# A change to a kernel

A Trainium2 kernel in raw Bass. Each change is traced through the code before it is run; then its result is given, and at the end why.

## The inputs

From the reference program:

~~~python
kernel_name = 'mk_recurrent_d1_jaxref_r2_0768df'
_drawn_inputs = setup_inputs
def setup_inputs(seed: int=0):
    np.random.seed(seed)
    _w = jnp.asarray
    def _L0_attn_setup():
        import jax, jax.numpy as jnp
        import numpy as np
        B, T, D, R = (8, 1024, 1024, 4)
        key = jax.random.key(seed)
        ks = jax.random.split(key, 9)
        u = jax.random.normal(ks[0], (B, T, D), dtype=jnp.float32)
        a = 3.0 + 0.2 * jax.random.uniform(ks[1], (D,), dtype=jnp.float32)
        b = 0.02 * jax.random.normal(ks[2], (D,), dtype=jnp.float32)
        c = 0.02 * jax.random.normal(ks[3], (D,), dtype=jnp.float32)
        d = 0.02 * jax.random.normal(ks[4], (D,), dtype=jnp.float32)
        gate_w = jax.random.normal(ks[5], (D, D), dtype=jnp.float32) / np.float32(np.sqrt(D))
        gate_b = jnp.zeros((D,), dtype=jnp.float32)
        d_lr_u = 0.02 * jax.random.normal(ks[6], (D, R), dtype=jnp.float32)
        d_lr_v = 0.02 * jax.random.normal(ks[7], (R, D), dtype=jnp.float32)
        return {'u': u, 'a': a, 'b': b, 'c': c, 'd': d, 'gate_w': gate_w, 'gate_b': gate_b, 'd_lr_u': d_lr_u, 'd_lr_v': d_lr_v}
    _L0_attn_in = _L0_attn_setup()
    def _L0_ffn_setup():
        import jax, jax.numpy as jnp
        import numpy as np
        TOP_K = 2
        key = jax.random.key(seed)
        ks = jax.random.split(key, 5)
        B, S, D, INTER, E = (4, 1024, 1024, 1024, 8)
        x = jax.random.normal(ks[0], (B, S, D), dtype=jnp.float32)
        w1 = jax.random.normal(ks[1], (INTER, D), dtype=jnp.float32) * (1.0 / np.sqrt(D))
        w3 = jax.random.normal(ks[2], (INTER, INTER), dtype=jnp.float32) * (1.0 / np.sqrt(INTER))
        w2 = jax.random.normal(ks[3], (D, INTER), dtype=jnp.float32) * (1.0 / np.sqrt(INTER))
        wr = jax.random.normal(ks[4], (E, D), dtype=jnp.float32) * (1.0 / np.sqrt(D))
        return {'x': x, 'w1': w1, 'w3': w3, 'w2': w2, 'wr': wr}
    _L0_ffn_in = _L0_ffn_setup()
    _d = {'L0_attn_u': _L0_attn_in['u'], 'L0_attn_a': _L0_attn_in['a'], 'L0_attn_b': _L0_attn_in['b'], 'L0_attn_c': _L0_attn_in['c'], 'L0_attn_d': _L0_attn_in['d'], 'L0_attn_gate_w': _L0_attn_in['gate_w'], 'L0_attn_gate_b': _L0_attn_in['gate_b'], 'L0_attn_d_lr_u': _L0_attn_in['d_lr_u'], 'L0_attn_d_lr_v': _L0_attn_in['d_lr_v'], 'L0_ffn_w1': _L0_ffn_in['w1'], 'L0_ffn_w3': _L0_ffn_in['w3'], 'L0_ffn_w2': _L0_ffn_in['w2'], 'L0_ffn_wr': _L0_ffn_in['wr']}
    _x0 = _d['L0_attn_u']
    _d['L0_attn_u'] = jax.random.normal(jax.random.fold_in(jax.random.key(seed), 1), (4, 1024, 1024), dtype=_x0.dtype)
    del _x0
    return _d
def setup_inputs(seed=0):
    import zlib
    import numpy as np
    out = dict(_drawn_inputs(seed))
    spreads = {'L0_attn_gate_b': (0.0, 0.8)}
    factors = {'L0_attn_a': 8.0,
     'L0_attn_b': 8.0,
     'L0_attn_c': 8.0,
     'L0_attn_gate_w': 4.385,
     'L0_attn_d_lr_u': 8.0,
     'L0_attn_d_lr_v': 8.0,
     'L0_ffn_w1': 7.842,
     'L0_ffn_w3': 2.955,
     'L0_ffn_wr': 8.0}
    for name, (base, spread) in spreads.items():
        noise = np.random.default_rng([zlib.crc32(name.encode()), seed]).standard_normal(out[name].shape)
        drawn = base * np.exp(spread * noise) if base else spread * noise
        out[name] = jnp.asarray(drawn.astype(out[name].dtype))
    for name, factor in factors.items():
        out[name] = (out[name] * factor).astype(out[name].dtype)
    return out
~~~

## The kernel

This version passes the check below. Parts that the changes do not touch are left out, as marked.

~~~python
from contextlib import ExitStack
import concourse.bass as bass
from concourse import mybir
P = 128
D = 1024
KT = D // P
TOK = 4096
SEQ = 1024
UT = 1024
HT = 512
E = 8
RANK = 4
EPS = 1e-5
Q = 32
NQ = P // Q
QC = D // NQ
NU = 4
GATE = 4
L2 = 5
NN = L2 + NU
# ... lines 21 to 24 left out
JOBS = [(u, r) for u in (2, 3, 0, 1) for r in range(KT)] + [("wr", 0)]
# ... lines 26 to 42 left out
PLACE = (
    dict(a=(0, None), c=(1, None), h0=(2, None), l0=(3, None), h1=(4, None), l1=(5, None), b=(6, None), d=(7, None),
         f=(8, None), h3=(2, 0), l3=(3, 0), h2=(4, 1), l2=(5, 1), h4=(8, "T4"), h5=(3, 2), o=(6, "T1"), h6=(5, 3)),
    dict(a=(2, 2), c=(4, 3), b=(8, 4), h0=(1, 4), l0=(6, ("o", 0)), h1=(3, 5), l1=(0, 5), d=(5, 6), f=(7, 6), h2=(1, 7),
         h3=(6, 7), h4=(3, 8), h5=(0, 8), h6=(1, 9), o=(6, 10)),
# ... lines 48 to 55 left out
    dict(a=(1, 38), c=(6, 38), h0=(7, 39), l0=(8, 39), b=(4, 40), d=(3, 40), h1=(0, 41), l1=(2, 41), f=(5, ("p", 5)),
         p=(7, 42), h2=(8, 42), h3=(0, 43), h4=(2, 43), h5=(8, 44), h6=(5, 44)),
    dict(a=(0, 45), c=(4, 45), h0=(2, 46), l0=(6, 46), b=(8, 47), d=(1, 47), h1=(5, 48), l1=(3, 48), f=(7, ("p", 6)),
         p=(2, 49), h2=(6, 49), h3=(5, 50), h4=(3, 50), h5=(6, 51), h6=(7, 51)),
    dict(a=(5, 52), c=(8, 52), h0=(3, 53), l0=(4, 53), b=(6, 54), d=(0, 54), h1=(7, 55), l1=(1, 55), f=(2, ("p", 7)),
# ... lines 61 to 66 stand in the diff
        self.seen = {}
    def wait_ge(self, sem, value):
        if value > self.seen.get(id(sem), 0):
            self.seen[id(sem)] = value
            self.eng.wait_ge(sem, value)
def counts(*names):
    return {name: k + 1 for k, name in enumerate(names)}
# ... lines 74 to 88 left out
    return 0 if n < GATE else 1 if n == GATE else 2
TILES = [(n, p, j) for n in range(NN) for p in range(7) for j in range(4)]
# ... lines 91 to 112 stand in the diff
        for b in "acbd" if n else "bd":
            q = PLACE[n][b][0]
            loaded[q] += 1
            loads[(n, b)] = (q, 16 * loaded[q])
    wloads = {(w, p): 16 * (w + (p == 4)) for w in (1, 2) for p in (0, 1, 2, 3, 4, 6)}
    wloads |= {(0, p): 16 for p in (4, 5)}
    bank, before_in_bank = {}, {}
# ... lines 120 to 132 left out
    with ExitStack() as ctx:
        def sb(name, shape, dt=F32):
            return ctx.enter_context(nc.sbuf_tensor(name, shape, dt))
        def ps(name, shape):
            return ctx.enter_context(nc.psum_tensor(name, shape, F32))
        def sem(name):
            return ctx.enter_context(nc.semaphore(name))
        def both(name):
            with nc.sbuf_tensor(name + "f", [P, 4, HT], F32) as f:
                pass
            return f, sb(name + "r", [P, 4, HT], F32R)
        with nc.sbuf_tensor("w2f", [P, KT, D], F32) as w2f:
# ... lines 145 to 147 left out
        for q in range(PLACES):
            if q == TAIL:
                with nc.sbuf_tensor("tail", [P, 4, HT], F32) as tail:
# ... lines 151 to 153 left out
        u3 = sb("u3", [P, 4, HT])
        rows = sb("rows", [P, 2, D])
        bcs = [sb(f"bc{h}", [P, 2, HT]) for h in range(2)]
# ... lines 157 to 163 stand in the diff
        nm = sb("nm", [P, 1])
        acs = sb("acs", [P, 2 * NU, 2, 4])
        ws = sb("ws", [P, KT])
# ... lines 167 to 178 left out
        def w_f(p, part):
            return W[p][part][0][:, :, :]
        def w_r(p, part):
            return W[p][part][1][:, :, :]
        def w_from(w, p):
            return {0: w_f(2, 1), 1: w_f(6, 1), 2: w_f(6, 0)}.get(p, w_f(p, 1)) if w == 0 else w_f(p, 1)
# ... lines 185 to 188 left out
        ones = lg[:, P:2 * P]
# ... lines 190 to 195 left out
        tag = routes[:, 960:992]
        Gt, Gi, pr = piece(st0, 128, KT, E), piece(st0, 192, KT, E), piece(st0, 256, KT, RANK)
# ... lines 198 to 205 stand in the diff
        lgp = [ps(f"lgp{i}", [P, HT]) for i in range(2)]
        spare = ps("spare", [P, HT])
        acc = [lgp[1], spare]
        s_row = [sem(f"s_row{i}") for i in range(2)]
# ... lines 210 to 216 stand in the diff
        s_ln = sem("s_ln")
        s_dv = sem("s_dv")
        s_hi = sem("s_hi")
        s_lo = sem("s_lo")
        s_t = sem("s_t")
        s_x0 = {b: [sem(f"s_x0{b}{k}") for k in range(PIECES[b])] for b in "ac"}
        s_w0 = {b: [sem(f"s_w0{b}{k}") for k in range(PIECES[b])] for b in "ac"}
        s_xh0 = sem("s_xh0")
# ... lines 225 to 230 stand in the diff
        s_sws = sem("s_sws")
        s_swl = sem("s_swl")
        s_fd = sem("s_fd")
        s_fs = sem("s_fs")
        s_mm = sem("s_mm")
# ... lines 236 to 244 left out
        s_ph = sem("s_ph")
# ... lines 246 to 257 left out
        s_one = sem("s_one")
# ... lines 259 to 264 left out
        s_x8 = sem("s_x8")
        s_oz = sem("s_oz")
        s_ft = sem("s_ft")
        s_fm = sem("s_fm")
        s_fe = sem("s_fe")
        s_fin = sem("s_fin")
# ... lines 271 to 276 stand in the diff
            on.wait_ge(s_row[q % 2], 16 * (q // 2 + 1))
        def job_done(on, q):
            on.wait_ge(s_st2, q + 1)
        def part(v, b, k):
            m = 4 // PIECES[b]
            return v[:, k * m:(k + 1) * m, :]
        def xf(n, name):
            return X[PLACE[n][name][0]][0][:, :, :]
        def xr(n, name):
            return X[PLACE[n][name][0]][1][:, :, :]
# ... lines 287 to 290 left out
        def vacated(on, n, name):
            was = PLACE[n][name][1]
            if was is None:
                return
            if was == "T4":
                on.wait_ge(s_t, TS[(0, 4)])
                on.wait_ge(s_hi, HI[(0, 2)])
                on.wait_ge(s_lo, LO[(0, 2)])
            elif was == "T1":
                on.wait_ge(s_t, TS[(0, 1)])
                on.wait_ge(s_lq, LQ[(0, "b")])
            elif isinstance(was, tuple):
                for j in range(4):
                    c_gone(on, was[1], 4 if was[0] == "o" else 1, j)
            else:
                on.wait_ge(s_mm, done(was))
        def raw_in(on, n, b):
            if n == 0 and b in "ac":
                for s in s_x0[b]:
                    on.wait_ge(s, 16)
            elif RAW <= n < GATE:
                on.wait_ge(s_ln, LN[(n, b)])
            elif n in FOLDED:
                on.wait_ge(s_fs, FOLD[(n, b)])
            else:
                loaded_in(on, n, b)
# ... lines 317 to 319 left out
        def x_in(on, n, i):
            on.wait_ge(s_lo, LO[(n, i)])
        def w_in(on, w, i):
# ... lines 323 to 328 stand in the diff
            on.wait_ge(s_xo0, PART[(b, k)])
            on.wait_ge(s_wo0, PART[(b, k)])
# ... lines 331 to 353 left out
        def c_gone(on, n, i, j):
# ... lines 355 to 363 left out
            else:
                on.wait_ge(s_ph, PH[(n, i)])
        def bank_free(on, n, i, j):
            was = before_in_bank[(n, i, j)]
            if was is None:
                return
            if was[1] < 2:
                on.wait_ge(s_pa, pa(*was))
            elif was[:2] == (0, 3):
                on.wait_ge(s_p3, was[2] + 1)
# ... lines 374 to 387 stand in the diff
        fb_user = {}
        for t, b in bank.items():
# ... lines 390 to 392 left out
        def _(eng):
            on = Waits(eng)
            def row(q):
                if q >= 2:
                    job_done(on, q - 2)
                of, r = JOBS[q]
# ... lines 399 to 412 left out
            def first_block(b, k):
                src = xa[k] if b == "a" else part(xT[BATCH[0], 1, 0], b, k)
                eng.dma_start(part(xf(0, b), b, k), src).then_inc(s_x0[b][k], 16)
            def first_weights(b, k):
                src = w11[k] if b == "a" else part(wB[0, 0, 1], b, k)
                eng.dma_start(part(w_from(0, "ac".index(b)), b, k), src).then_inc(s_w0[b][k], 16)
            def weights(w, p, o, k):
                if w:
                    on.wait_ge(s_mm, done(7 * ((GATE, L2)[w - 1] - 1) + p))
                eng.dma_start(w_f(p, 1), wB[w, o - 1, k - 1]).then_inc(s_wl[p], 16)
# ... lines 423 to 480 left out
            for t in range(4, len(TILES)):
# ... lines 482 to 542 left out
                    save(save_at[(n, p, j)])
                if n == NN - 1:
# ... lines 545 to 551 stand in the diff
                            eng.dma_start(w2f[:, 4 * r:4 * r + 4, :],
                                          w2T.rearrange("(k p) n -> p k n", p=P)[:, 4 * r:4 * r + 4, :]).then_inc(s_w2, 16)
                    if at == (3, 2):
                        on.wait_ge(s_oz, 1)
# ... lines 556 to 579 stand in the diff
                count[0] += 1
                ins.then_inc(s_po, 1)
                on.wait_ge(s_po, count[0])
# ... lines 583 to 589 left out
            on.wait_ge(s_ln, LN[(GATE - 1, "d")])
# ... lines 591 to 597 stand in the diff
            count = [0]
            def link(ins):
# ... lines 600 to 606 stand in the diff
                of, r = JOBS[q]
                buf = job_buf(q)
                if of == "w1":
                    eng.activation(buf, buf, ACT.Copy, accum_out=ws[:, r:r + 1]).then_inc(s_st2, 1)
                    return
                if of == "wr":
                    eng.activation(buf[0:E, :], buf[0:E, :], ACT.Copy, accum_out=wrs[0:E, :]).then_inc(s_st2, 1)
# ... lines 614 to 618 left out
            def first_block(b, k):
                on.wait_ge(s_x0[b][k], 16)
                eng.activation(part(xr(0, "h" + "01"[b == "c"]), b, k), part(xf(0, b), b, k), ACT.Copy).then_inc(s_xh0, 1)
# ... lines 622 to 628 stand in the diff
            def high(n, i):
                vacated(on, n, f"h{i}")
                if i in (0, 1, 6):
                    raw_in(on, n, x_from(n, i))
                else:
                    on.wait_ge(s_t, TS[(n, {2: 2, 3: 3, 4: 4, 5: 1}[i])])
                eng.activation(xr(n, f"h{i}"), xf(n, x_from(n, i)), ACT.Copy).then_inc(s_hi, 1)
            def weights(w, p):
                if p in (0, 1, 4):
                    on.wait_ge(s_wl[p], wloads[(w, p)])
                else:
                    on.wait_ge(s_s, SS[(w, {5: 1, 2: 2, 3: 3, 6: 4}[p])])
                if (w, p) == (0, 6):
                    on.wait_ge(s_wo, WO[(0, 2)])
                eng.activation(w_r(p, 0), w_from(w, p), ACT.Copy).then_inc(s_wh, 1)
# ... lines 644 to 675 left out
            def store(n, i, j):
                if n < GATE and i in OUT_OF:
                    c_ready(on, n, i, j)
                    o, h = OUT_OF[i]
                    eng.dma_start(H_d[n, o, h, :, j, :], c_buf(n, i, j)).then_inc(
                        s_ss[j] if i == 6 else s_sg[j] if i == 4 else s_su[j], 16)
# ... lines 682 to 692 stand in the diff
                if t > 4:
# ... lines 694 to 710 stand in the diff
                        weights(0, 5)
                    if at == (4, 0):
                        weights(0, 6)
# ... lines 714 to 775 left out
            evict(NN - 1, 6, 3)
# ... lines 777 to 784 stand in the diff
            def three(o, sh, sl_, mh, ml, first, last):
                eng.matmul(o, sh, mh, start=first, stop=False, skip_group_check=True)
# ... lines 787 to 810 stand in the diff
                wh, wl = w_r(i, 0), w_r(i, 1)
# ... lines 812 to 819 stand in the diff
                    else:
                        ins = three(o, xh[:, k, js], xl[:, k, js], wh[:, k, :], wl[:, k, :], first, last)
                ins.then_inc(s_mm, 1)
            def logits(n, b):
                kh, h = BLK[b]
                on.wait_ge(s_cst, 16)
                raw_in(on, n, b)
                if n and kh == 0:
                    on.wait_ge(s_rt, 2 * n + h - 1)
                for k in range(4):
                    for q in range(NQ):
                        ins = eng.matmul(lgp[h][Q * q:Q * (q + 1), 0:P].rearrange("p (j i) -> p j i", i=Q),
                                         wr32[:, 4 * kh + k, :], in_group(xf(n, b)[:, k, :], q),
                                         start=(kh == 0 and k == 0), stop=(kh == 1 and k == 3))
                ins.then_inc(s_lq, 1)
            def aggregate(n, i, of):
                o, h = OUT_OF[i]
                on.wait_ge(s_pz, 2)
                on.wait_ge(s_rt, 2 * NU)
                u = SOURCE[n]
                for j in of:
                    c_ready(on, n, i, j)
                    for q in range(NQ):
                        ins = eng.matmul(acc[o][Q * q:Q * (q + 1), 0:P].rearrange("p (k i) -> p k i", i=Q),
# ... lines 844 to 876 stand in the diff
                    on.wait_ge(s_um, 1)
                    on.wait_ge(s_one, 1)
                    on.wait_ge(s_rt, 2 * NU)
                    eng.matmul(lgp[0][:, 0:RANK], ones, prs[:, :], start=True, stop=True).then_inc(s_at, 1)
# ... lines 881 to 896 stand in the diff
            count = [0]
            def link(ins):
                count[0] += 1
                ins.then_inc(s_dv, 1)
                on.wait_ge(s_dv, count[0])
            def tt(o, a, b, op):
                return eng.tensor_tensor(o, a, b, op)
            def stats_turned(s):
                on.wait_ge(s_mv, MV[s])
                on.wait_ge(s_po, 3)
                if MV[s] > 1:
                    on.wait_ge(s_mvd, 16 * NQ * (MV[s] - 1))
                eng.transpose(mvs[:, :], mvu[:, s, :]).then_inc(s_mvs, 1)
            def first_block(b, k):
                on.wait_ge(s_xh0, PART[(b, k)])
                h = "01"[b == "c"]
                tt(part(xr(0, "l" + h), b, k), part(xf(0, b), b, k), part(xr(0, "h" + h), b, k).bitcast(F32),
# ... lines 914 to 922 stand in the diff
                on.wait_ge(s_bc[h], 16 * BACK[h][n])
                mean, rstd = (bcs[h][:, r, :].unsqueeze(1).to_broadcast([P, 4, HT]) for r in range(2))
                link(tt(xf(n, b), xf(n, b), mean, ALU.subtract))
                tt(xf(n, b), xf(n, b), rstd, ALU.mult).then_inc(s_ln, 1)
            def fold(n, b):
# ... lines 928 to 933 left out
                for j in range(4):
                    o = 4 * kh + j
                    ins = eng.scalar_tensor_tensor(v[:, j, :], mean, ws[:, o:o + 1], v[:, j, :], ALU.mult, ALU.subtract)
                link(ins)
                tt(v, v, rstd, ALU.mult).then_inc(s_fd, 1)
            def low(n, i):
                on.wait_ge(s_hi, HI[(n, i)])
# ... lines 941 to 949 stand in the diff
                    raw_in(on, n, "d")
                    if n < GATE:
                        on.wait_ge(s_lq, LQ[(n, "d")])
                    if n == RAW:
                        on.wait_ge(s_xs[3], 16)
                tt(xr(n, lo_place(n, i)), xf(n, x_from(n, i)), xr(n, f"h{i}").bitcast(F32), ALU.subtract).then_inc(s_lo, 1)
            def x_sum(n, k):
# ... lines 957 to 970 stand in the diff
                    raw_in(on, n, "b")
                    if aside:
                        vacated(on, n, "f")
                    elif n:
                        on.wait_ge(s_hi, HI[(n, 0)])
                        on.wait_ge(s_lo, LO[(n, 0)])
                    else:
                        on.wait_ge(s_xo0, PART[("a", 3)])
                        on.wait_ge(s_t, TS[(0, 2)])
                    if n < GATE and not aside:
                        on.wait_ge(s_lq, LQ[(n, "a")])
                    tt(f if aside else a, b, a, ALU.subtract).then_inc(s_t, 1)
# ... lines 983 to 1002 left out
                else:
                    raw_in(on, n, "c")
                    on.wait_ge(s_t, TS[(n, 2)])
                    if n:
                        on.wait_ge(s_hi, HI[(n, 1)])
                        on.wait_ge(s_lo, LO[(n, 1)])
                    else:
                        on.wait_ge(s_xo0, PART[("c", 1)])
# ... lines 1011 to 1014 left out
                    tt(c, c, a if aside else f, ALU.subtract).then_inc(s_t, 1)
            def w_sum(w, k):
                def lo_of(p):
# ... lines 1018 to 1024 stand in the diff
                        for p in (3, 4):
                            on.wait_ge(s_wl[p], wloads[(w, p)])
# ... lines 1027 to 1041 stand in the diff
                        on.wait_ge(s_s, SS[(w, 3)])
                    tt(w_from(w, 2), lo_of(5), lo_of(2), ALU.subtract).then_inc(s_s, 1)
                else:
                    on.wait_ge(s_s, SS[(w, 2)])
                    if w == 0:
                        on.wait_ge(s_wo0, PART[("c", 1)])
                    else:
                        on.wait_ge(s_wl[6], wloads[(w, 6)])
                    tt(lo_of(6), lo_of(6), w_from(w, 2), ALU.subtract).then_inc(s_s, 1)
            def low_weights(w, p):
                on.wait_ge(s_wh, WH[(w, p)])
                if p == 2:
                    on.wait_ge(s_s, SS[(w, 4 if w else 2)])
                elif p == 5:
                    on.wait_ge(s_s, SS[(w, 2)])
                elif p == 4:
                    on.wait_ge(s_s, SS[(w, 1)])
                tt(w_r(p, 1), w_from(w, p), w_r(p, 0).bitcast(F32), ALU.subtract).then_inc(s_wo, 1)
# ... lines 1060 to 1095 left out
            def gated(i, j):
# ... lines 1097 to 1103 left out
                ins = eng.scalar_tensor_tensor(buf, buf, 1.0, xt[:, k % 4, :], ALU.add, ALU.mult,
                                               accum_out=us[:, h, e:e + 1])
                if h == 0 and j == 3:
                    link(ins)
                    ins = eng.tensor_scalar(ug8[:, 4 * o:4 * o + 4, :], first8, 0.5, None, ALU.mult)
# ... lines 1109 to 1115 left out
            def logits_normalized():
# ... lines 1117 to 1119 left out
                for s in range(2 * RAW):
                    of = L[:, 4 * s:4 * s + 4, :]
# ... lines 1122 to 1128 left out
            def two_greatest():
# ... lines 1130 to 1132 left out
                of = L[:, :, :]
                for r in range(2):
# ... lines 1135 to 1139 left out
                    if r == 0:
                        link(eng.scalar_tensor_tensor(rest, chosen[0], -3.0e38, of, ALU.mult, ALU.add))
                        of = rest
# ... lines 1143 to 1185 left out
                on.wait_ge(s_y, 1)
                eng.transpose(yt[:, :, :].rearrange("p k e -> p (k e)"), y[:, :, :].rearrange("p k e -> p (k e)")).then_inc(s_yt, 1)
# ... lines 1188 to 1211 stand in the diff
                    if at == (2, 0):
                        w_sum(0, 2)
                        low(0, 2)
                    if at == (2, 1):
                        low_weights(0, 2)
# ... lines 1217 to 1235 stand in the diff
                        low(0, 6)
                    if at == (5, 0):
# ... lines 1238 to 1245 left out
                if n == GATE and t - 2 >= 4 * 7 * GATE and tile_of(t - 2)[1] in OUT_OF:
                    gated(*tile_of(t - 2)[1:])
                if n == L2 and at in ((0, 0), (0, 1)):
                    gated(6, 2 + j)
# ... lines 1250 to 1258 stand in the diff
                if n > L2 and at == (0, 1):
                    low(n, 1)
# ... lines 1261 to 1326 left out
                if n == L2:
                    if at == (1, 2):
# ... lines 1329 to 1337 stand in the diff
            on.wait_ge(s_ye, 16 * NQ * NQ)
            link(tt(fin, gate8, y8, ALU.mult))
            tt(fin, fin, x8, ALU.add).then_inc(s_fin, 1)
# ... lines 1341 to 1369 left out
~~~

## The check

Each version is built for the chip and then run in the instruction-level simulator with its race detector on. The run must end, and the outputs must be finite and agree with the reference within bounds. A version can fail by a data race, a semaphore race, a deadlock, NaN or inf, wrong values, a read of memory that it has not written, or a refusal by the build. The simulator fills memory that was never written with NaN and refuses most reads of bytes that still belong to an earlier tile.

## Change 1, to the kernel above

~~~diff
--- before.py
+++ after.py
@@ -61,6 +61,7 @@
          p=(3, 56), h2=(4, 56), h3=(7, 57), h4=(1, 57), h5=(4, 58), h6=(2, 58)),
 )
 TAIL, TAIL_AFTER = 7, 59
+ROW_OF = tuple(Q * q + (0 if q % 2 else Q - E) for q in range(NQ))
 class Waits:
     def __init__(self, eng):
         self.eng = eng
@@ -91,22 +92,23 @@
 def tile_of(t):
     n, p, j = TILES[t]
     return n, order(n)[p], j
-HI = counts(*((0, i) for i in (3, 2, 4, 5, 6)), *((n, i) for n in range(1, NN) for i in range(7)))
+HI = counts(*((0, i) for i in (2, 4, 5, 6)), *((n, i) for n in range(1, NN) for i in range(7)))
 LO = HI
-TS = counts(*((0, k) for k in (3, 2, 4, 1)), *((n, k) for n in range(1, NN) for k in (1, 2, 4, 3)))
-SS = counts(*((0, k) for k in (3, 1, 2, 4)), *((w, k) for w in (1, 2) for k in (1, 3, 2, 4)))
-WH = counts(*((0, p) for p in (3, 2, 4, 5, 6)), *((1, p) for p in range(5)), (2, 0), (1, 5), (2, 1), (1, 6),
+TS = counts(*((0, k) for k in (2, 4, 1)), *((n, k) for n in range(1, NN) for k in (1, 2, 4, 3)))
+SS = counts(*((0, k) for k in (1, 2, 4)), *((w, k) for w in (1, 2) for k in (1, 3, 2, 4)))
+WH = counts(*((0, p) for p in (4, 2, 5, 6)), *((1, p) for p in range(5)), (2, 0), (1, 5), (2, 1), (1, 6),
             *((2, p) for p in range(2, 7)))
-WO = counts(*((0, p) for p in (3, 2, 4, 5, 6)), *((w, p) for w in (1, 2) for p in range(7)))
+WO = counts(*((0, p) for p in (2, 4, 5, 6)), *((w, p) for w in (1, 2) for p in range(7)))
 LN = counts(*((n, b) for n in range(RAW, GATE) for b in "acbd"))
 LQ = counts(*((n, b) for n in range(GATE) for b in "acbd"))
 FOLD = counts(*((n, b) for n in FOLDED for b in "acbd"))
-PH = counts(*((n, i) for n in range(L2, NN) for i in (1, 4, 5, 6)))
+PH = counts(*((n, i) for n in range(L2, NN - 1) for i in (1, 4, 5, 6)), *((NN - 1, i) for i in (4, 5, 1, 6)))
 GX = counts(*((i, j) for i in OUT_OF for j in range(4)))
 MV = counts(*(2 * u + h for u in (2, 3, 0, 1) for h in range(2)))
 BACK = (counts(*range(RAW, GATE)), counts(*range(RAW, GATE), *((n, h) for n in FOLDED for h in range(2))))
 PIECES = {"a": 4, "c": 2}
 PART = counts(*((b, k) for b in "ac" for k in range(PIECES[b])))
+HALVES = (slice(0, 2), slice(2, 4))
 def program(nc, x, xT, xa, wB, w11, w1, wr, w2T, small, out):
     loads, loaded = {}, [0] * PLACES
     for n in range(NN):
@@ -157,7 +159,6 @@
         cst = sb("cst", [P, CN])
         L = sb("L", [P, TOK // P, E])
         lg = sb("lg", [P, KT * Q])
-        ident = sb("ident", [P, P])
         mhalf = sb("mhalf", [P, 4])
         iota = sb("iota", [P, E])
         mvu = sb("mvu", [P, 2 * NU, Q])
@@ -198,8 +199,8 @@
         xt = rows[:, :, :].rearrange("p a n -> p (a n)").rearrange("p (t n) -> p t n", n=HT)
         wr32 = cst[:, CW:CW + KT * Q].rearrange("p (k e) -> p k e", e=Q)
         tb = tail[:, :, :].rearrange("p a n -> p (a n)")
-        o32 = tb[:, 0:KT * Q].rearrange("p (k e) -> p k e", e=Q)
-        y8, x8, fin = tb[:, 256:512], tb[:, 512:768], tb[:, 768:1024]
+        o32 = [tb[:, c + Q:c + 5 * Q] for c in (0, 5 * Q)]
+        y8, x8, fin = tb[:, 512:768], tb[:, 768:1024], tb[:, 1024:1280]
         gate8 = u3[:, 0, 0:QC]
         yt = lg[:, 0:KT * Q].rearrange("p (k e) -> p k e", e=Q)
         main = [ps(f"main{i}", [P, HT]) for i in range(BANKS)]
@@ -210,7 +211,6 @@
         s_pl = [sem(f"s_pl{i}") for i in range(PLACES)]
         s_wl = [sem(f"s_wl{i}") for i in range(7)]
         s_cst = sem("s_cst")
-        s_id = sem("s_id")
         s_po = sem("s_po")
         s_pz = sem("s_pz")
         s_xs = [sem(f"s_xs{b}") for b in "acbd"]
@@ -225,6 +225,13 @@
         s_xo0 = sem("s_xo0")
         s_wh0 = sem("s_wh0")
         s_wo0 = sem("s_wo0")
+        s_wc = sem("s_wc")
+        s_td = sem("s_td")
+        s_hq = sem("s_hq")
+        s_lz = sem("s_lz")
+        s_sd = sem("s_sd")
+        s_wq = sem("s_wq")
+        s_wz = sem("s_wz")
         s_wh = sem("s_wh")
         s_wo = sem("s_wo")
         s_s = sem("s_s")
@@ -271,6 +278,7 @@
         s_cp = sem("s_cp")
         s_out = sem("s_out")
         rows8 = [slice(Q * q, Q * q + E) for q in range(NQ)]
+        last8 = [slice(r, r + E) for r in ROW_OF]
         def job_buf(q):
             return rows[:, q % 2, :]
         def job_loaded(on, q):
@@ -323,6 +331,8 @@
             if w == 0 and i < 2:
                 b = "ac"[i]
                 on.wait_ge(s_wo0, PART[(b, PIECES[b] - 1)])
+            elif w == 0 and i == 3:
+                on.wait_ge(s_wz, 2)
             else:
                 on.wait_ge(s_wo, WO[(w, i)])
         def part_in(on, b, k):
@@ -374,14 +384,14 @@
             else:
                 on.wait_ge(s_pv, pv(*was))
         job_at = {at: q for q, at in enumerate(
-            [(0, *at) for at in ((2, 1), (2, 3), (3, 0), (3, 1), (3, 3), (4, 0), (4, 2), (5, 0), (6, 0), (6, 2))]
-            + [(1, *at) for at in ((0, 1), (0, 3), (1, 2), (2, 2), (3, 2), (4, 1), (5, 1), (6, 0), (6, 2))]
-            + [(2, *at) for at in ((0, 1), (0, 3), (1, 2), (2, 2), (3, 0), (3, 2), (4, 1), (5, 1), (6, 0), (6, 2))]
+            [(0, *at) for at in ((3, 3), (4, 1), (4, 3), (5, 0), (5, 2), (6, 0), (6, 1), (6, 3))]
+            + [(1, *at) for at in ((0, 1), (0, 3), (1, 2), (2, 1), (2, 3), (3, 2), (4, 1), (5, 1), (6, 0), (6, 2))]
+            + [(2, *at) for at in ((0, 1), (0, 3), (1, 2), (2, 1), (2, 3), (3, 0), (3, 2), (4, 1), (5, 1), (6, 0), (6, 2))]
             + [(3, *at) for at in ((0, 1), (0, 3), (1, 1), (1, 3), (2, 2), (3, 0), (3, 2), (4, 1), (5, 0), (5, 2), (6, 0),
                                    (6, 2))])}
-        turned_at = {(0, 4, 0): 4, (0, 6, 0): 5, (2, 1, 3): 6, (2, 5, 1): 7, (3, 1, 3): 0, (3, 2, 3): 1, (3, 3, 3): 2,
+        turned_at = {(0, 6, 0): 4, (1, 1, 1): 5, (2, 1, 3): 6, (2, 5, 1): 7, (3, 1, 3): 0, (3, 2, 3): 1, (3, 3, 3): 2,
                      (3, 5, 1): 3}
-        back_at = {(0, 4, 1): (2, 0), (0, 6, 1): (2, 1), (2, 2, 0): (3, 0), (2, 5, 2): (3, 1)}
+        back_at = {(0, 6, 1): (2, 0), (1, 1, 2): (2, 1), (2, 2, 0): (3, 0), (2, 5, 2): (3, 1)}
         save_at = {(1, 4, 3): "a", (1, 5, 2): "c", (2, 0, 1): "b", (2, 1, 0): "d"}
         ending = [bank[(NN - 1, 6, j)] for j in range(4)]
         FB = [b for b in range(BANKS) if b not in ending][0]
@@ -545,7 +555,7 @@
                     if at == (3, 0):
                         on.wait_ge(s_oz, 1)
                         for q in range(NQ):
-                            eng.dma_start(x8[rows8[q], :], x[0:E, q * QC:(q + 1) * QC]).then_inc(s_x8, 16)
+                            eng.dma_start(x8[last8[q], :], x[0:E, q * QC:(q + 1) * QC]).then_inc(s_x8, 16)
                     if at == (3, 1):
                         on.wait_ge(s_mm, done(7 * (NN - 1) + 1))
                         for r in range(2):
@@ -556,24 +566,19 @@
                         on.wait_ge(s_yt, 1)
                         for q in range(NQ):
                             for g in range(NQ):
-                                eng.dma_start(y8[rows8[q], :].rearrange("e (k c) -> e k c", c=P)[:, :, Q * g:Q * (g + 1)],
+                                eng.dma_start(y8[last8[q], :].rearrange("e (k c) -> e k c", c=P)[:, :, Q * g:Q * (g + 1)],
                                               yt[rows8[g], 2 * q:2 * q + 2, :]).then_inc(s_ye, 16)
             on.wait_ge(s_fin, 1)
-            for q in range(NQ // 2):
-                eng.dma_start(out[0:E, q * QC:(q + 1) * QC], fin[rows8[q], :]).then_inc(s_out, 16)
+            eng.dma_start(out[0:E, 0:2 * QC].rearrange("e (q c) -> q e c", c=QC),
+                          fin[ROW_OF[0]:ROW_OF[0] + 2 * E, :]).then_inc(s_out, 16)
             on.wait_ge(s_cp, 16 * (TOK // P))
-            on.wait_ge(s_out, 16 * NQ)
+            on.wait_ge(s_out, 16 * 2)
         @block.gpsimd
         def _(eng):
             on = Waits(eng)
-            eng.memset(ident[:, :], 0.0).then_inc(s_po, 1)
             eng.memset(mhalf[:, :], -0.5).then_inc(s_po, 1)
-            on.wait_ge(s_po, 2)
-            eng.affine_select(out=ident[:, :], in_=ident[:, :], compare_op=ALU.not_equal, fill=1.0,
-                              base=0, pattern=[[-1, P]], channel_multiplier=1).then_inc(s_id, 1)
             eng.iota(iota[:, :], pattern=[[-1, E]], base=E, channel_multiplier=0,
-                     allow_small_or_imprecise_dtypes=True).then_inc(s_id, 1)
-            eng.memset(ones, 1.0).then_inc(s_one, 1)
+                     allow_small_or_imprecise_dtypes=True).then_inc(s_po, 1)
             eng.memset(mvu[:, :, 8:Q], 0.0).then_inc(s_po, 1)
             count = [3]
             def link(ins):
@@ -591,7 +596,7 @@
             eng.memset(Pz, 0.0).then_inc(s_pz, 1)
             eng.memset(y[:, :, E:Q], 0.0).then_inc(s_y, 1)
             on.wait_ge(s_mm, done(TAIL_AFTER))
-            eng.memset(tb[:, 0:D], 0.0).then_inc(s_oz, 1)
+            eng.memset(tb[:, 0:D + QC], 0.0).then_inc(s_oz, 1)
         @block.scalar
         def _(eng):
             on = Waits(eng)
@@ -600,7 +605,7 @@
                 count[0] += 1
                 ins.then_inc(s_ac, 1)
                 on.wait_ge(s_ac, count[0])
-            on.wait_ge(s_po, 2)
+            on.wait_ge(s_po, 1)
             eng.activation(nm[:, :], mhalf[:, 0:1], ACT.Silu)
             def row_sums(q):
                 job_loaded(on, q)
@@ -622,7 +627,20 @@
             def first_weights(b, k):
                 p = "ac".index(b)
                 on.wait_ge(s_w0[b][k], 16)
+                if (b, k) == ("a", 0):
+                    eng.activation(w_r(0, 0)[:, 0, 0:2 * P], w_from(0, 0)[:, 0, 0:2 * P], ACT.Copy).then_inc(s_wc, 1)
+                    eng.activation(w_r(0, 0)[:, 0, 2 * P:HT], w_from(0, 0)[:, 0, 2 * P:HT], ACT.Copy).then_inc(s_wh0, 1)
+                    return
                 eng.activation(part(w_r(p, 0), b, k), part(w_from(0, p), b, k), ACT.Copy).then_inc(s_wh0, 1)
+            def high3(e):
+                vacated(on, 0, "h3")
+                on.wait_ge(s_td, e + 1)
+                of = HALVES[e]
+                eng.activation(xr(0, "h3")[:, of, :], xf(0, "f")[:, of, :], ACT.Copy).then_inc(s_hq, 1)
+            def weights3(e):
+                on.wait_ge(s_sd, e + 1)
+                of = HALVES[e]
+                eng.activation(w_r(3, 0)[:, of, :], w_f(3, 1)[:, of, :], ACT.Copy).then_inc(s_wq, 1)
             def activated(n, b):
                 on.wait_ge(s_fd, FOLD[(n, b)])
                 eng.activation(xf(n, b), xf(n, b), ACT.Silu, scale=-1.0).then_inc(s_fs, 1)
@@ -682,11 +700,16 @@
             for k in range(PIECES["a"]):
                 first_block("a", k)
                 first_weights("a", k)
-            for k in range(PIECES["c"]):
-                first_block("c", k)
-                first_weights("c", k)
+            first_block("c", 0)
+            first_weights("c", 0)
+            first_block("c", 1)
             for j in range(4):
                 evict(0, 0, j)
+            first_weights("c", 1)
+            for e in range(2):
+                weights3(e)
+            for e in range(2):
+                high3(e)
             for t in range(4, len(TILES)):
                 n, p, j = TILES[t]
                 at, m = (p, j), n + 1
@@ -694,17 +717,12 @@
                     evict(*tile_of(t - 1))
                     store(*tile_of(t - 2))
                 if n == 0:
-                    if at == (1, 0):
-                        weights(0, 3)
-                    if at == (1, 3):
-                        high(0, 3)
                     if at == (2, 0):
+                        weights(0, 4)
                         high(0, 2)
                         weights(0, 2)
                     if at == (2, 2):
                         high(0, 4)
-                    if at == (3, 0):
-                        weights(0, 4)
                     if at == (3, 1):
                         high(0, 5)
                     if at == (3, 3):
@@ -777,8 +795,8 @@
             on.wait_ge(s_fm, 1)
             eng.activation(gate8, main[FB][:, 0:QC], ACT.Silu).then_inc(s_fe, 1)
             on.wait_ge(s_fin, 1)
-            for q in range(NQ // 2, NQ):
-                eng.dma_start(out[0:E, q * QC:(q + 1) * QC], fin[rows8[q], :]).then_inc(s_out, 16)
+            eng.dma_start(out[0:E, 2 * QC:4 * QC].rearrange("e (q c) -> q e c", c=QC),
+                          fin[ROW_OF[2]:ROW_OF[2] + 2 * E, :]).then_inc(s_out, 16)
         @block.tensor
         def _(eng):
             on = Waits(eng)
@@ -787,24 +805,50 @@
                 eng.matmul(o, sh, ml, start=False, stop=False, skip_group_check=True)
                 return eng.matmul(o, sl_, mh, start=False, stop=last, skip_group_check=True)
             def warm(idle, times):
-                on.wait_ge(s_id, 1)
+                on.wait_ge(s_one, 1)
                 for q in range(times):
-                    eng.transpose(idle[:, q % 4 * P:(q % 4 + 1) * P], ident[:, :], ident[:, :])
+                    eng.matmul(idle[:, q % 4 * P:(q % 4 + 1) * P], ones, ones, start=True, stop=True)
             def first_product(k):
-                part_in(on, "a", k)
                 xh, xl = xr(0, "h0"), xr(0, "l0")
                 wh, wl = w_r(0, 0), w_r(0, 1)
+                out_of = [main[bank[(0, 0, j)]][:, :] for j in range(4)]
+                js = [slice(j * P, (j + 1) * P) for j in range(4)]
+                if k == 0:
+                    on.wait_ge(s_xh0, PART[("a", 0)])
+                    for j in range(4):
+                        if j < 2:
+                            on.wait_ge(s_wc, 1)
+                        else:
+                            on.wait_ge(s_wh0, PART[("a", 0)])
+                        eng.matmul(out_of[j], wh[:, k, js[j]], xh[:, k, :], start=True, stop=False, skip_group_check=True)
+                    on.wait_ge(s_xo0, PART[("a", 0)])
+                    for j in range(4):
+                        eng.matmul(out_of[j], wh[:, k, js[j]], xl[:, k, :], start=False, stop=False, skip_group_check=True)
+                    on.wait_ge(s_wo0, PART[("a", 0)])
+                    for j in range(4):
+                        eng.matmul(out_of[j], wl[:, k, js[j]], xh[:, k, :], start=False, stop=False, skip_group_check=True)
+                    return
+                part_in(on, "a", k)
                 for j in range(4):
+                    ins = three(out_of[j], wh[:, k, js[j]], wl[:, k, js[j]], xh[:, k, :], xl[:, k, :], False, False)
+                    if k == 3:
+                        ins.then_inc(s_mm, 1)
+            def second_product(k):
+                xh, xl = xr(0, "h1"), xr(0, "l1")
+                wh, wl = w_r(1, 0), w_r(1, 1)
+                part_in(on, "c", k * PIECES["c"] // 4)
+                for j in range(4):
+                    bank_free(on, 0, 1, j)
                     js = slice(j * P, (j + 1) * P)
-                    ins = three(main[bank[(0, 0, j)]][:, :], wh[:, k, js], wl[:, k, js], xh[:, k, :], xl[:, k, :],
-                                k == 0, False)
+                    ins = three(main[bank[(0, 1, j)]][:, :], wh[:, k, js], wl[:, k, js], xh[:, k, :], xl[:, k, :],
+                                False, k == 3)
                     if k == 3:
                         ins.then_inc(s_mm, 1)
             def product(n, i, j):
                 w = layer_of(n)
                 o = main[bank[(n, i, j)]][:, :]
                 bank_free(on, n, i, j)
-                if (n, i) != (0, 1):
+                if (n, i) != (0, 3):
                     w_in(on, w, i)
                     x_in(on, n, i)
                 xh, xl = xr(n, f"h{i}"), xr(n, lo_place(n, i))
@@ -812,8 +856,9 @@
                 js = slice(j * P, (j + 1) * P)
                 begins, ends = (i in [c[e] for c in chains(n)] for e in (0, -1))
                 for k in range(4):
-                    if (n, i) == (0, 1):
-                        part_in(on, "c", k * PIECES["c"] // 4)
+                    if (n, i) == (0, 3):
+                        on.wait_ge(s_wz, k // 2 + 1)
+                        on.wait_ge(s_lz, k // 2 + 1)
                     first, last = begins and k == 0, ends and k == 3
                     if n < L2:
                         ins = three(o, wh[:, k, js], wl[:, k, js], xh[:, k, :], xl[:, k, :], first, last)
@@ -844,33 +889,31 @@
                                          Pz[:, 8 * u + 4 * h + j, :], in_group(c_buf(n, i, j), q),
                                          start=(n == L2 and h == 0 and j == 0), stop=(n == NN - 1 and h == 1 and j == 3))
                 return ins
-            def last_product(r, of):
+            def last_product(o):
                 on.wait_ge(s_w2, 32)
-                on.wait_ge(s_ft, 1 + r // 2)
+                on.wait_ge(s_ft, 2 - o)
                 on.wait_ge(s_pv, pv(*fb_user[FB]))
-                for k in of:
+                for k in range(4 * o, 4 * o + 4):
                     for q in range(NQ):
-                        ins = eng.matmul(main[FB][Q * q:Q * (q + 1), 0:QC], o32[:, k, :], w2f[:, k, q * QC:(q + 1) * QC],
+                        c = Q * (k + 1 + k // 4) - (ROW_OF[q] - Q * q)
+                        ins = eng.matmul(main[FB][Q * q:Q * (q + 1), 0:QC], tb[:, c:c + Q], w2f[:, k, q * QC:(q + 1) * QC],
                                          start=(k == 4), stop=(k == 3))
                 return ins
-            warm(spare, 18)
+            warm(spare, 16)
             for k in range(4):
                 first_product(k)
-            for t in range(4, len(TILES)):
+            for k in range(4):
+                second_product(k)
+            for t in range(7, len(TILES)):
                 n, p, j = TILES[t]
                 at = (p, j)
-                product(*tile_of(t))
+                if (n, p) != (0, 1):
+                    product(*tile_of(t))
                 if n == 0:
                     if at == (1, 3):
                         for b in "acbd":
                             logits(0, b)
-                if n == 1 and at == (0, 1):
-                    logits(1, "a")
-                    logits(1, "c")
-                if n == 1 and at == (1, 1):
-                    logits(1, "b")
-                    logits(1, "d")
-                if n in (2, 3) and at == (0, 3):
+                if n in (1, 2, 3) and at == (0, 3):
                     for b in "acbd":
                         logits(n, b)
                 if n == L2 and at == (3, 2):
@@ -881,16 +924,10 @@
                 if n > L2 and at == (0, 1):
                     for i in (1, 4, 5, 6):
                         aggregate(n - 1, i, range(4)).then_inc(s_ph, 1)
-                if n == NN - 1 and at == (5, 1):
-                    for i in (1, 4):
-                        aggregate(n, i, range(4)).then_inc(s_ph, 1)
-                if n == NN - 1 and at == (6, 1):
-                    aggregate(n, 5, range(4)).then_inc(s_ph, 1)
-            aggregate(NN - 1, 6, range(3))
-            last_product(0, (4, 5))
-            aggregate(NN - 1, 6, range(3, 4)).then_inc(s_ph, 1)
-            last_product(1, (6, 7))
-            last_product(2, range(4)).then_inc(s_fm, 1)
+            for i in (4, 5, 1, 6):
+                aggregate(NN - 1, i, range(4)).then_inc(s_ph, 1)
+            last_product(1)
+            last_product(0).then_inc(s_fm, 1)
         @block.vector
         def _(eng):
             on = Waits(eng)
@@ -914,9 +951,32 @@
                    ALU.subtract).then_inc(s_xo0, 1)
             def first_weights(b, k):
                 on.wait_ge(s_wh0, PART[(b, k)])
+                if (b, k) == ("a", 0):
+                    on.wait_ge(s_wc, 1)
                 p = "ac".index(b)
                 tt(part(w_r(p, 1), b, k), part(w_from(0, p), b, k), part(w_r(p, 0), b, k).bitcast(F32),
                    ALU.subtract).then_inc(s_wo0, 1)
+            def difference(e):
+                for b in "bd":
+                    raw_in(on, 0, b)
+                of = HALVES[e]
+                tt(xf(0, "f")[:, of, :], xf(0, "d")[:, of, :], xf(0, "b")[:, of, :], ALU.subtract).then_inc(s_td, 1)
+            def low3(e):
+                on.wait_ge(s_hq, e + 1)
+                vacated(on, 0, "l3")
+                of = HALVES[e]
+                tt(xr(0, "l3")[:, of, :], xf(0, "f")[:, of, :], xr(0, "h3")[:, of, :].bitcast(F32),
+                   ALU.subtract).then_inc(s_lz, 1)
+            def weights_difference(e):
+                for s in s_w0["a"]:
+                    on.wait_ge(s, 16)
+                on.wait_ge(s_wl[5], wloads[(0, 5)])
+                of = HALVES[e]
+                tt(w_f(3, 1)[:, of, :], w_f(2, 1)[:, of, :], w_f(5, 1)[:, of, :], ALU.subtract).then_inc(s_sd, 1)
+            def low_weights3(e):
+                on.wait_ge(s_wq, e + 1)
+                of = HALVES[e]
+                tt(w_r(3, 1)[:, of, :], w_f(3, 1)[:, of, :], w_r(3, 0)[:, of, :].bitcast(F32), ALU.subtract).then_inc(s_wz, 1)
             def normalize(n, b):
                 h = BLK[b][1]
                 loaded_in(on, n, b)
@@ -941,9 +1001,9 @@
                 if i < 2:
                     vacated(on, n, f"l{i}")
                     raw_in(on, n, x_from(n, i))
-                elif n == 0 and i in (2, 3):
-                    vacated(on, 0, f"l{i}")
-                    on.wait_ge(s_t, TS[(0, i)])
+                elif (n, i) == (0, 2):
+                    vacated(on, 0, "l2")
+                    on.wait_ge(s_t, TS[(0, 2)])
                 elif i != 6:
                     on.wait_ge(s_t, TS[(n, {2: 4, 3: 3, 4: 4, 5: 1}[i])])
                 else:
@@ -957,14 +1017,10 @@
                 a, b, c, d = (xf(n, q) for q in "abcd")
                 f = xf(n, "f")
                 aside = 1 < n < GATE
-                if (n, k) == (0, 3):
-                    raw_in(on, 0, "b")
-                    raw_in(on, 0, "d")
-                    tt(f, d, b, ALU.subtract).then_inc(s_t, 1)
-                elif (n, k) == (0, 2):
+                if (n, k) == (0, 2):
                     raw_in(on, 0, "a")
-                    on.wait_ge(s_hi, HI[(0, 3)])
-                    on.wait_ge(s_lo, LO[(0, 3)])
+                    on.wait_ge(s_hq, 2)
+                    on.wait_ge(s_lz, 2)
                     tt(f, f, a, ALU.add).then_inc(s_t, 1)
                 elif k == 1:
                     raw_in(on, n, "a")
@@ -1018,7 +1074,7 @@
                     return w_f(p, 1)
                 if k == 1:
                     if w == 0:
-                        on.wait_ge(s_s, SS[(0, 3)])
+                        on.wait_ge(s_sd, 2)
                         on.wait_ge(s_wl[4], wloads[(0, 4)])
                         tt(lo_of(5), lo_of(5), lo_of(4), ALU.add).then_inc(s_s, 1)
                     else:
@@ -1027,15 +1083,9 @@
                         on.wait_ge(s_mm, done(7 * ((GATE, L2)[w - 1] - 1) + 5))
                         tt(lo_of(5), lo_of(3), lo_of(4), ALU.add).then_inc(s_s, 1)
                 elif k == 3:
-                    if w == 0:
-                        for s in s_w0["a"]:
-                            on.wait_ge(s, 16)
-                        on.wait_ge(s_wl[5], wloads[(0, 5)])
-                        tt(lo_of(3), lo_of(2), lo_of(5), ALU.subtract).then_inc(s_s, 1)
-                    else:
-                        on.wait_ge(s_wl[2], wloads[(w, 2)])
-                        on.wait_ge(s_s, SS[(w, 1)])
-                        tt(lo_of(3), lo_of(2), lo_of(3), ALU.subtract).then_inc(s_s, 1)
+                    on.wait_ge(s_wl[2], wloads[(w, 2)])
+                    on.wait_ge(s_s, SS[(w, 1)])
+                    tt(lo_of(3), lo_of(2), lo_of(3), ALU.subtract).then_inc(s_s, 1)
                 elif k == 2:
                     on.wait_ge(s_s, SS[(w, 1)])
                     if w:
@@ -1188,24 +1238,29 @@
             def aggregate_turned(o):
                 on.wait_ge(s_ph, PH[(NN - 1, 5 if o else 6)])
                 on.wait_ge(s_oz, 1)
-                eng.transpose(o32[:, 4 * o:4 * o + 4, :].rearrange("p k e -> p (k e)"), acc[o][:, 0:P]).then_inc(s_ft, 1)
-            for b in "ac":
-                for k in range(PIECES[b]):
-                    first_block(b, k)
-                    first_weights(b, k)
-            w_sum(0, 3)
+                eng.transpose(o32[o], acc[o][:, 0:P]).then_inc(s_ft, 1)
+            eng.memset(ones, 1.0).then_inc(s_one, 1)
+            for k in range(PIECES["a"]):
+                first_block("a", k)
+                first_weights("a", k)
+            first_block("c", 0)
+            first_weights("c", 0)
+            first_block("c", 1)
+            weights_difference(0)
+            first_weights("c", 1)
+            weights_difference(1)
+            for e in range(2):
+                low_weights3(e)
+            for e in range(2):
+                difference(e)
+            for e in range(2):
+                low3(e)
             for t in range(4, len(TILES)):
                 n, p, j = TILES[t]
                 at, m = (p, j), n + 1
                 if t > 4:
                     evict(*tile_of(t - 1))
                 if n == 0:
-                    if at == (1, 0):
-                        low_weights(0, 3)
-                    if at == (1, 1):
-                        x_sum(0, 3)
-                    if at == (1, 2):
-                        low(0, 3)
                     if at == (1, 3):
                         x_sum(0, 2)
                         w_sum(0, 1)
@@ -1217,19 +1272,20 @@
                     if at == (2, 2):
                         x_sum(0, 4)
                     if at == (2, 3):
+                        low(0, 4)
+                    if at == (3, 0):
+                        low_weights(0, 4)
+                    if at == (3, 1):
                         x_sum(0, 1)
-                    if at == (3, 0):
+                    if at == (3, 2):
                         w_sum(0, 4)
-                        low(0, 4)
-                    if at == (3, 1):
-                        low_weights(0, 4)
                     if at == (3, 3):
                         low(0, 5)
                     if at == (4, 0):
+                        low_weights(0, 5)
                         for q in range(4):
                             upper(q)
                         logits_turned(0)
-                        low_weights(0, 5)
                     if at == (4, 2):
                         low_weights(0, 6)
                     if at == (4, 3):
@@ -1250,9 +1306,9 @@
                 if n == GATE - 1 and at == (4, 1):
                     logits_normalized()
                 if n in (1, 2, 3):
-                    if at == ((2, 0) if n == 1 else (1, 3)):
+                    if at == (1, 3):
                         logits_turned(2 * n)
-                    if at == ((4, 0) if n == 1 else (3, 0)):
+                    if at == (3, 0):
                         logits_turned(2 * n + 1)
                 if n in FOLDED and at == (0, 0):
                     fold(n, "d")
@@ -1329,9 +1385,8 @@
                         mean_of_gated()
                     if at == (5, 2):
                         attention()
-                if n == NN - 1 and at == (6, 2):
-                    aggregate_turned(1)
             evict(NN - 1, 6, 3)
+            aggregate_turned(1)
             aggregate_turned(0)
             on.wait_ge(s_x8, 16 * NQ)
             on.wait_ge(s_fe, 1)
~~~

### Trace

1. The diff in order.
- New `ROW_OF`.
- `HI`, `TS`, `SS`, `WH`, `WO` lose their (0,3) entries; `PH` reorders the last layer; new `HALVES`.
- `ident` goes. `o32` becomes two column ranges of `tb`; `y8`, `x8`, `fin` move.
- `s_id` goes; seven semaphores arrive.
- `w_in` gets a case for i == 3.
- `job_at`, `turned_at`, `back_at` move.
- The x8, y8 and out DMAs use new rows.
- gpsimd drops two memsets and the select.
- Scalar gets half-block helpers and a new prologue; `weights(0, 4)` moves.
- PE gets a new `warm`, a split `first_product`, a `second_product`, loop start 7, moved logits and a moved final aggregate.
- Vector gets halves, a new prologue, moved sums and `aggregate_turned(1)` at the end.

2. Do the counters follow issue order? Vector x sums: 2 at (1,3), 4 at (2,2), 1 at (3,1), which is `TS` 2,4,1. Weight sums: 1 at (1,3), 2 at (2,0), 4 at (3,2), which is `SS`. Scalar weights: 4 then 2 at (2,0), 5 at (3,3), 6 at (4,0), which is `WH`. Low weights: 2 at (2,1), 4 at (3,0), 5 at (4,0), 6 at (4,2), which is `WO`. Highs and lows go 2,4,5,6. All agree.

3. First product, k = 0. `s_wc` covers columns 0:256 of `w_r(0,0)[:,0]`, so j = 0,1 wait on it and j = 2,3 wait `s_wh0` 1. Vector waits both before the low part. The xl pass waits `s_xo0` 1, the wl pass `s_wo0` 1. Each of the four banks gets one `start=True`, and k = 1..3 pass False. At k = 3 each j increments `s_mm`, giving 4.

4. Second product. It accumulates in the banks of (0,0,j). Could PE overwrite a partial before scalar copies it? `bank_free(on, 0, 1, j)` waits `s_pa` for (0,0,j) before every j, the first trip included. Parts: k*2//4 = 0,0,1,1, so waits of 5,5,6,6 on `s_xo0` and `s_wo0`. `s_mm` reaches 8 in j order. The loop then starts at t = 7, skips the product and runs only logits(0). No tile is lost or doubled.

5. Prologue cycle? Scalar evicts (0,0,j) before `first_weights("c", 1)`. Those evictions need only the a parts. Vector gets `weights_difference(0)` out, then waits `s_wh0` 6, which scalar supplies after evicting. `weights3(e)` needs `s_sd` 1, 2; `low_weights3` needs `s_wq`; `difference` needs loads; `high3` needs `s_td`; `low3` needs `s_hq`. Every chain ends at an earlier instruction. PE at k = 2 of the second product waits `s_wo0` 6, supplied on the way. No cycle.

6. Overlaps. h3 takes place 2 and l3 place 3, those of h0 and l0; both helpers call `vacated`, done(0), so PE has finished them. `f` in place 8 is written by `difference`, read by scalar after `s_td`, and read by vector only after `s_hq`, which carries the vector write's completion. `f += a` waits `s_hq` 2 and `s_lz` 2. `w_f(3,1)` is read by scalar behind `s_sd`, then overwritten behind `s_wq`. `w_sum(0, 1)` overwrites `w_f(5,1)`, which both halves read earlier on vector; it waits `s_sd` 2. `weights(0, 6)` waits `WO[(0, 2)]`, now 1, which is the right increment for the last reader of `w_f(6,0)` besides w_sum 4, itself covered by SS.

7. Product (0,3): for k = 0..3 it waits `s_wz` and `s_lz` 1,1,2,2, matching halves 0:2 and 2:4. Layers 1 to 3 wait `s_wz` 2.

8. `ones`: vector memsets `lg[:, P:2P]` and increments `s_one`; `warm` and the later `ones` matmul both wait it. The ones tile is F32 [128,128] in SBUF, the output a bank slice of 128 columns, so the operand is legal. gpsimd's `s_po` reaches 1 with mhalf, 2 iota, 3 mvu, and `count = [3]` still fits. Iota readers stand in left-out lines; whether one names `s_id` is not shown. The same holds for a hidden lookup of a removed (0,3) key.

9. Jobs: the old lists count 10+9+10+12 = 41, the new 8+10+11+12 = 41. Stats 4 (jobs 0..3) turn at (0,6,0), after job 3 at (5,0). Stats 5 (jobs 4..7) turn at (1,1,1), after (6,3). Its back copy is at (1,1,2), before layer 2's blocks could be normalised by any place vacated late in layer 1; that call is left out.

10. logits(1) after (0,3). Does vector stall on LQ while PE needs an eviction? Main has five banks, as two `lgp` and `spare` take three, so PE can run two more tiles past tile (0,1) on banks already evicted. The exact x_sum(1) calls are left out. `s_rt` 1 and 2 come from layer 0's logits_turned.

11. Final aggregates in order 4,5,1,6. PH gives 13,14,15,16. Output o = 1 was complete once 5 was done in the old order, and o = 0 with 6. With C11 in 1, the pairs are {4,5} and {1,6}, so turning acc[1] at 14 is sound if `OUT_OF` (left out) is so. Could an eviction need `s_ph` of its own layer? For layers 5 to 7 PE already aggregates all four only after the whole layer, so the four outputs coexist and no such wait can be present.

12. Row shift. `ROW_OF` = 24, 32, 88, 96. `o32[0]` is columns 32:160, `o32[1]` 192:320. k = 0, even q: c = 32-24 = 8, columns 8:40, with 24 zeros and then e 0..7 landing on output rows 24..31. k = 1: c = 40, whose leading columns 40:64 are e 8..31 of k = 0, zero because Pz is zeroed beyond E. k = 4: c = 192-24 = 168, leading 168:192 in the memset gap 160:192. k = 7, odd: c = 288, end 320. The memset covers 0:1280 and fin ends at 1280, so y8 512:768 and x8 768:1024 do not meet o32. `start` at k = 4 and `stop` at k = 3 fit the order 1 then 0, with `s_ft` 1 then 2.

13. Out DMAs. `fin[24:40]` and `fin[88:104]` are [16,256] against [2,8,256]. Element order q, e, c equals row order 24+8q+e, so values are right. Each side has 4096 elements, and the SBUF side steps partitions only in dim 0, as the Trainium skill's DMA page requires. Whether the builder accepts unequal ranks is not shown. `s_out` reaches 32, which is awaited.

14. Weighing: no printed line yields a race, a cycle or a wrong value. The riskiest new access is PE accumulating the second product in the banks scalar is copying, closed by `bank_free(on, 0, 1, j)`. The remaining doubts are build refusals: the rank of the out DMA and hidden uses of removed names. The forecast is that it passes.

Verdict before the run: it passes the check (chance of passing: 77 in 100).

### Result

The version passed the check. It also gave the right result on a Trainium2 chip.

## Why change 1 passed

A near version failed with a semaphore race:

~~~text
SemaphoreRace: Activation (I-479) increments semaphore 142:s_xh0 from 1 to 2 and is not ordered after DVE (I-5401)'s wait for it >= 1, which can be met by DVE (I-5399) (incremented it to 1) and also by this update: on hardware the wait may pass after either.
~~~

From that version to this one:

~~~diff
--- before.py
+++ after.py
@@ -200,5 +200,5 @@
         wr32 = cst[:, CW:CW + KT * Q].rearrange("p (k e) -> p k e", e=Q)
         tb = tail[:, :, :].rearrange("p a n -> p (a n)")
-        o32 = tb[:, Q:Q + KT * Q].rearrange("p (k e) -> p k e", e=Q)
+        o32 = [tb[:, c + Q:c + 5 * Q] for c in (0, 5 * Q)]
         y8, x8, fin = tb[:, 512:768], tb[:, 768:1024], tb[:, 1024:1280]
         gate8 = u3[:, 0, 0:QC]
@@ -699,6 +699,5 @@
                         s_ss[j] if i == 6 else s_sg[j] if i == 4 else s_su[j], 16)
             for k in range(PIECES["a"]):
-                if k:
-                    first_block("a", k)
+                first_block("a", k)
                 first_weights("a", k)
             first_block("c", 0)
@@ -897,9 +896,9 @@
                 for k in range(4 * o, 4 * o + 4):
                     for q in range(NQ):
-                        c = Q * (k + 1) - (ROW_OF[q] - Q * q)
+                        c = Q * (k + 1 + k // 4) - (ROW_OF[q] - Q * q)
                         ins = eng.matmul(main[FB][Q * q:Q * (q + 1), 0:QC], tb[:, c:c + Q], w2f[:, k, q * QC:(q + 1) * QC],
                                          start=(k == 4), stop=(k == 3))
                 return ins
-            warm(spare, 18)
+            warm(spare, 16)
             for k in range(4):
                 first_product(k)
@@ -1240,8 +1239,6 @@
                 on.wait_ge(s_ph, PH[(NN - 1, 5 if o else 6)])
                 on.wait_ge(s_oz, 1)
-                eng.transpose(o32[:, 4 * o:4 * o + 4, :].rearrange("p k e -> p (k e)"), acc[o][:, 0:P]).then_inc(s_ft, 1)
+                eng.transpose(o32[o], acc[o][:, 0:P]).then_inc(s_ft, 1)
             eng.memset(ones, 1.0).then_inc(s_one, 1)
-            on.wait_ge(s_x0["a"][0], 16)
-            eng.tensor_copy(part(xr(0, "h0"), "a", 0), part(xf(0, "a"), "a", 0)).then_inc(s_xh0, 1)
             for k in range(PIECES["a"]):
                 first_block("a", k)
~~~

The easiest place to break was the opening handshake on `s_xh0`. Vector's `first_block` waits `on.wait_ge(s_xh0, PART[(b, k)])`, and PE's new `k == 0` branch waits `PART[("a", 0)]`, which is 1. The count identifies a part only if the increments come in one order. Here scalar issues all six of them: `first_block("a", k)` for k = 0..3, then the two c parts. So a count of 1 means the high part of a, k = 0.

The near version skipped k = 0 on scalar with `if k:` and had vector do it: `eng.tensor_copy(part(xr(0, "h0"), "a", 0), ...).then_inc(s_xh0, 1)`. Scalar's first increment was then `first_block("a", 1)`, held by `s_x0["a"][1]` and by the waits before it in scalar's own order, such as `s_w0["a"][0]`. Nothing ordered it after vector's copy or vector's wait for 1. The message names this: the Activation increment, I-479, is not ordered after the wait of DVE I-5401, which DVE I-5399 or that update can meet. I-5399 is likely the tensor copy.

The message faults a further increment that can also meet a wait and is ordered neither after that wait nor after the increments that the wait counted. In the version that passed, scalar's second increment is not ordered after vector's wait for 1 either, but it follows scalar's first increment in the same in-order engine, so the wait cannot pass before a, k = 0 is ready. The unconditional `first_block("a", k)` on scalar gives that order.

The trace in hindsight. The forecast was right. Steps 3 to 5 carried the opening: the thresholds `s_wc` 1, `s_wh0` 1 and 5, 5, 6, 6 recount correctly. Step 3 used `s_xo0` and `s_wo0` without asking which engine raises `s_xh0`, the risk that the near version exposes; step 14 named bank reuse as riskiest instead. The pass settles two doubts of steps 8 and 13: the out DMA's differing ranks build, and no hidden line still needs `s_id` or a removed (0, 3) key. Step 4's predecessor bank, step 5's view of the evictions, step 9's late normalisation, step 10's five banks and step 11's pairing through `OUT_OF` rested on left-out lines.

To carry over. When a prologue step moves between engines but keeps its counting semaphore, list every increment by engine and check that each later one is ordered after the earlier increments, by issue from the same engine where all are on compute instructions (not DMAs), or after the waits for the smaller counts.
